# A change to a kernel

A Trainium2 kernel in raw Bass. Each change is traced through the code before it is run; then its result is given, and at the end why.

## The inputs

From the reference program:

~~~python
kernel_name = 'mk_gnn_preln_d4_gnn_r8_4cb9cf'
~~~

The reference program's inputs, by name, type and shape:

~~~text
x: float32 [1250, 512]
src: int32 [20000]
dst: int32 [20000]
edge_attr_8: float32 [20000, 8]
node_vec1: float32 [1250, 1]
L0_gnn_f_w1: float32 [64, 16]
L0_gnn_f_b1: float32 [16]
L0_gnn_f_w2: float32 [16, 16]
L0_gnn_f_b2: float32 [16]
L0_gnn_s1_w: float32 [4, 16, 512]
L0_gnn_s1_b: float32 [4, 512]
L0_gnn_b1_w: float32 [4, 16, 512]
L0_gnn_b1_b: float32 [4, 512]
L0_gnn_wq: float32 [4, 512, 512]
L0_gnn_bq: float32 [4, 512]
L0_gnn_wk: float32 [4, 512, 512]
L0_gnn_bk: float32 [4, 512]
L0_gnn_wv: float32 [4, 512, 512]
L0_gnn_bv: float32 [4, 512]
L0_gnn_wo: float32 [4, 512, 512]
L0_gnn_bo: float32 [4, 512]
L0_gnn_s2_w: float32 [4, 16, 512]
L0_gnn_s2_b: float32 [4, 512]
L0_gnn_b2_w: float32 [4, 16, 512]
L0_gnn_b2_b: float32 [4, 512]
L0_gnn_m_w1: float32 [4, 512, 512]
L0_gnn_m_b1: float32 [4, 512]
L0_gnn_m_w2: float32 [4, 512, 512]
L0_gnn_m_b2: float32 [4, 512]
L1_gnn_W1_0: float32 [512, 512]
L1_gnn_W1_1: float32 [512, 512]
L1_gnn_b1: float32 [512]
L1_gnn_gamma: float32 [512]
L1_gnn_beta: float32 [512]
L1_gnn_W2_0: float32 [512, 512]
L1_gnn_W2_1: float32 [512, 512]
L1_gnn_b2: float32 [512]
L2_gnn_Wq: float32 [512, 512]
L2_gnn_bq: float32 [512]
L2_gnn_Wk: float32 [512, 512]
L2_gnn_bk: float32 [512]
L2_gnn_Wv: float32 [512, 512]
L2_gnn_bv: float32 [512]
L2_gnn_Wo: float32 [512, 512]
L2_gnn_bo: float32 [512]
L2_gnn_ln_att_g: float32 [512]
L2_gnn_ln_att_b: float32 [512]
L2_gnn_ln_ff_g: float32 [512]
L2_gnn_ln_ff_b: float32 [512]
L2_gnn_W1: float32 [1024, 512]
L2_gnn_b1: float32 [1024]
L2_gnn_W2: float32 [512, 1024]
L2_gnn_b2: float32 [512]
L3_gnn_W1: float32 [512, 256]
L3_gnn_b1: float32 [256]
L3_gnn_W2: float32 [256, 512]
L3_gnn_b2: float32 [512]
~~~

## The kernel

This version passes the check below. Parts that the changes do not touch are left out, as marked.

~~~python
import numpy as np
import concourse.bass as bass
from concourse import mybir
# ... lines 4 to 9 stand in the diff
ACT = mybir.ActivationFunctionType
AX = mybir.AxisListType
N, D, E = 1250, 512, 20000
P, NT = 125, 10
KC = D // 128
EC = E // P
G = 8
NG = EC // G
BH = 8
LAYERS = 4
CHUNKS = [(0, 500), (500, 500), (1000, 250)]
# ... lines 21 to 24 left out
SK = 111
# ... lines 26 to 33 left out
class At:
    def __init__(self, base, per=0, layer=None):
        self.base, self.per, self.layer = base, per, layer
    def value(self, k):
        return self.base + k if self.layer is None else self.layer * self.per + (self.base + k)
def wait(eng, sem, at, k=0):
    if at.layer is not None:
        assert at.base + k > 0, "a loop's wait must be positive in its first turn"
    if at.base + k > 0:
        eng.wait_ge(sem, at.value(k))
def build(nc, A):
    ctx = ExitStack()
# ... lines 46 to 51 stand in the diff
            top[0] += words
            assert top[0] <= WORDS, top[0]
            return a
        def view(at, rows, *shape):
            ap = arena[0:rows, at:at + int(np.prod(shape))]
            if len(shape) == 2:
                ap = ap.rearrange("p (a b) -> p a b", a=shape[0])
            if len(shape) == 3:
                ap = ap.rearrange("p (a b c) -> p a b c", a=shape[0], b=shape[1])
            return ap
        aX, aV = region(NT * D), region(NT * D)
        aT1, aT2, aT3 = region(KC * N), region(KC * N), region(KC * N)
        aP, aPT, aLC = region(2 * N), region(2 * N), region(2 * N)
        aW = region(4 * KC * D)
        aR = region(BH * N)
        aO = region(D)
        SMALL = 1500
        X = view(aX, P, NT, D)
        V = view(aV, P, NT, D)
        T1 = view(aT1, 128, KC, N)
        T2 = view(aT2, 128, KC, N)
        T3 = view(aT3, 128, KC, N)
        H8 = view(aT2, 128, 2 * KC, N)
        DENSE = view(aT3, P, NT, N)
        LC = view(aLC, P, 2, N)
        PR = view(aP, P, 2, N)
        PT = view(aPT, P, 2, NT * P)
        W = view(aW, 128, 4, KC * D)
# ... lines 80 to 86 stand in the diff
        CWH, CWM = [view(r + k * D, SK, D).bitcast(BF16) for k in range(2)]; r += 2 * D
# ... lines 88 to 97 stand in the diff
            s[0] += int(np.prod(shape))
# ... lines 99 to 101 left out
        COLB, QBS = small(128, 12), small(128, 4)
# ... lines 103 to 107 left out
        BSEL = small(SK, 64).bitcast(BF16)[:, 0:P]
# ... lines 109 to 143 left out
        banks = ctx.enter_context(nc.psum_tensor("banks", [128, 8, 512], F32))
        def bank(b, rows=P, n=512):
            return banks[0:rows, b, 0:n]
# ... lines 147 to 163 left out
        names = """ends_in edges_in noise_in zero_ready cnt_zeroed neg_ready bia_cleared bia_cleared_late keyc_ready keyc_out keyb_in0 keyb_in1
            consts_ready gmax_ready gmax_all shift_ready exp_ready eq_ready eqd_ready grp_sum sums_out idx_ready
            counted lsum_ready lse_log lse_ready gathered mrg_diff mrg_exp mrg_log mrg_ready scattered
            lc_pre lc_log lc_ready phase_ready emb_ready emb_mm emb_act cond_mm cond_built cond_parts conds_clear
            conds_in cwr_in cws_ready
# ... lines 169 to 205 stand in the diff
        stage("dense", dense_in=16, dense_ready=NT)
        stage("prop1", grp_done=12, out_a=6, out_d=6)
# ... lines 208 to 221 stand in the diff
        stage("r3", w0_in=16, grp_done=NT, out_a=NT // 2, out_d=NT // 2)
        stage("ct", c_in0=8 * NT, c_in1=8 * NT, ct_done=NT, dense_ready=NT)
# ... lines 224 to 226 left out
        per = {n: sum(a.get(n, 0) for _, a in timeline[order.index("loop"):order.index("end")]) for n in names}
        def at(name, layer=None):
            k = order.index(name)
            inside = order.index("loop") < k < order.index("end")
            assert inside == (layer is not None), name
            def get(sem):
                base = sum(a.get(sem, 0) for _, a in timeline[:k])
                if inside:
                    return At(base, per[sem], layer)
                return At(base + (LAYERS - 1) * per[sem] * (k >= order.index("end")))
            return get
        def grp_free(eng, t, g, alternate=True):
            if g < 4:
                return
            if not alternate:
                wait(eng, S["out_a"], t("out_a"), g - 3)
            elif g % 2 == 0:
                wait(eng, S["out_a"], t("out_a"), (g - 4) // 2 + 1)
            else:
                wait(eng, S["out_d"], t("out_d"), (g - 4) // 2 + 1)
        @block.sync
        def _(sp):
            def load(dst, src, name):
                sp.dma_start(dst, src).then_inc(S[name], 16)
# ... lines 251 to 265 left out
            def loop_wait(name, at_, k=0):
                wait(sp, S[name], at_, k)
                sp.sem_inc(S["sp_passed"], 1)
# ... lines 269 to 282 left out
            for g in range(NG):
# ... lines 284 to 288 left out
                if g == 1:
# ... lines 290 to 292 left out
                    sp.wait_ge(S["neg_ready"], 1)
                if g >= 2:
# ... lines 295 to 323 stand in the diff
                    wait(sp, S["x_upd"], t("x_upd"), i - 1)
# ... lines 325 to 332 left out
            sp.wait_ge(S["dinv_ready"], 1)
            with nc.allow_non_contiguous_dma(reason="ten words of each partition, 5 KB in all"):
# ... lines 335 to 340 stand in the diff
                load(xs_rows[i], X[:, i, :], "x_saved")
            wait(sp, S["gb_used"], At(0), 1)
# ... lines 343 to 350 stand in the diff
            wait(sp, S["yT_out"], t("yT_out"))
            wait(sp, S["out_a"], t("out_a"))
            wait(sp, S["out_d"], t("out_d"))
            sp.wait_ge(S["scattered"], 16 * EC)
# ... lines 355 to 360 left out
            wait(sp, S["max_ready"], t("max_ready"), BH * NT)
            load(W[:, 3, :], A["w2"][3], "w3_in")
# ... lines 363 to 374 stand in the diff
            for i in range(NT):
                if i >= 2:
                    wait(sp, S["x_upd"], t("x_upd"), i - 1)
# ... lines 378 to 439 left out
        def _(v):
            mine = [0, None]
            def step(ins):
# ... lines 443 to 449 stand in the diff
                        o = v.bn_stats(BN[:, i, :], src[:, i, :])
# ... lines 451 to 463 left out
                for i in range(NT):
# ... lines 465 to 474 left out
                    else:
                        v.tensor_tensor(y, XN[:, i % 2, :], GB[:, 0, :], ALU.mult).then_inc(S["gate"], 1)
                        wait_gate()
                        if slope is None:
                            v.tensor_tensor(y, y, GB[:, 1, :], ALU.add).then_inc(S["y_ready"], 1)
                        else:
# ... lines 481 to 492 stand in the diff
                        o = v.tensor_tensor(dst[:, i, :], dst[:, i, :], bank(i % 4), ALU.add)
                    else:
                        o = v.tensor_copy(dst[:, i, :], bank(i % 4))
                    o.then_inc(S["x_upd"], 1)
# ... lines 497 to 502 stand in the diff
            def residual(t, stats=True):
                for i in range(NT):
                    wait(v, S[f"res_in{i % 2}"], t(f"res_in{i % 2}"), 16 * (i // 2 + 1))
                    v.tensor_tensor(X[:, i, :], X[:, i, :], Y[:, i % 2, :], ALU.add).then_inc(S["x_upd"], 1)
                    if i:
                        wait(v, S["x_upd"], t("x_upd"), i)
# ... lines 509 to 515 stand in the diff
                for j, (a, n) in enumerate(CHUNKS):
                    for which, dst in ((0, T2), (1, T3)):
                        for m in range(KC):
                            if g % 2:
                                wait(v, S["grp_done"], t("grp_done"), g + 1)
                                b = COLB[:, 4 * which + m:4 * which + m + 1]
                                if which == 0:
                                    o = v.tensor_scalar(dst[:, m, a:a + n], bank(g % 4, 128, n), b, scale, ALU.add, ALU.mult)
                                else:
# ... lines 525 to 543 stand in the diff
                    for m in range(chunks):
                        if g % 2:
                            wait(v, S["grp_done"], t("grp_done"), g + 1)
                            v.tensor_copy(dst[:, m, a:a + n], bank(g % 4, 128, n)).then_inc(S["out_d"], 1)
                        g += 1
# ... lines 549 to 557 left out
                v.scalar_tensor_tensor(dst, CWR, PARTM[:, 2:3], dst, ALU.mult, ALU.add).then_inc(S["cws_ready"], 1)
# ... lines 559 to 565 left out
                    v.tensor_scalar(c, c, float(2.0 ** -60), None, ALU.max).then_inc(S["lc_pre"], 1)
                else:
                    wait(v, S["lc_log"], t("lc_log"), i + 1)
                    v.scalar_tensor_tensor(c, c, 1.0e30, c, ALU.mult, ALU.min).then_inc(S["lc_ready"], 1)
# ... lines 570 to 579 left out
            def attention(t, heads, third):
# ... lines 581 to 604 left out
                def take_rows(i):
# ... lines 606 to 613 left out
                    v.tensor_tensor(OS.rearrange("p (h x) -> p h x", h=heads), bank(6 + i % 2).rearrange("p (h x) -> p h x", h=heads),
                                    rd.unsqueeze(2).to_broadcast([P, heads, D // heads]), ALU.mult).then_inc(S["o_ready"], 1)
                if not third:
# ... lines 617 to 623 stand in the diff
                        take_blocks(n - 1)
                    if n >= 2 and (n - 2) % heads == heads - 1:
                        take_rows((n - 2) // heads)
                    if not third and n < steps:
                        i, h = divmod(n, heads)
                        if 1 <= i < NT - 1 and h in (0, 2):
# ... lines 630 to 635 stand in the diff
            v.tensor_copy(DSTG, DSTJ)
            step(v.tensor_copy(KEYC, SRCJ))
            v.scalar_tensor_tensor(KEYC, KEYC, float(N), DSTG, ALU.mult, ALU.add).then_inc(S["keyc_ready"], 1)
# ... lines 639 to 733 left out
            step(v.scalar_tensor_tensor(tmp, tmp, BACK, attr, ALU.add, ALU.subtract))
# ... lines 735 to 740 stand in the diff
                t = at("n1", L)
                wait(v, S["xn_ready"], t("xn_ready"))
# ... lines 743 to 757 stand in the diff
            assert per_gates == GATES_PER_LAYER, per_gates
# ... lines 759 to 767 left out
            v.tensor_scalar(DINV, DEG, 1.0, None, ALU.max).then_inc(S["deg_clip"], 1)
            v.wait_ge(S["deg_sqrt"], 1)
            step(v.reciprocal(DINV, DINV))
            v.tensor_tensor(DINV, DINV, FLAG, ALU.mult).then_inc(S["dinv_ready"], 1)
# ... lines 772 to 775 left out
                v.scalar_tensor_tensor(DENSE[:, i, :], DENSE[:, i, :], DINV[:, i:i + 1], DINVB, ALU.mult, ALU.mult).then_inc(S["dense_ready"], 1)
            take_groups(at("prop1"), T2, KC)
            update(at("conv1"), V, add=False)
            norm(at("mid1"), V, "affine", dst=V, slope=0.01)
# ... lines 780 to 786 stand in the diff
                wait(v, S["xn_ready"], t("xn_ready"), i + 1 - NT)
# ... lines 788 to 799 stand in the diff
            residual(at("res2"))
# ... lines 801 to 804 left out
                v.tensor_scalar(V[:, g, 0:256], bank(g % 4, P, 256), 0.0, None, ALU.max).then_inc(S["out_d"], 1)
# ... lines 806 to 811 left out
                v.tensor_tensor(DENSE[:, i, i * P:(i + 1) * P], DENSE[:, i, i * P:(i + 1) * P], IDENT[0:P, 0:P], ALU.add).then_inc(S["dense_ready"], 1)
# ... lines 813 to 815 left out
            for i in range(NT):
                wait(v, S["upd_done"], t("upd_done"), i + 1)
                step(v.tensor_tensor(X[:, i, :], X[:, i, :], bank(i % 4), ALU.add))
                v.sem_inc(S["x_upd"], 1)
# ... lines 820 to 826 stand in the diff
                if kind == "relu":
# ... lines 828 to 837 left out
                for i in range(NT):
                    if i >= 2:
# ... lines 840 to 851 stand in the diff
                g = 0
                for j, (a, n) in enumerate(CHUNKS):
                    for which, dst in ((0, T2), (1, T3)):
                        for m in range(KC):
                            if g % 2 == 0:
                                wait(act, S["grp_done"], t("grp_done"), g + 1)
                                if which == 0:
                                    o = act.activation(dst[:, m, a:a + n], bank(g % 4, 128, n), ACT.Identity, bias=QBS[:, m:m + 1], scale=scale)
                                else:
                                    o = act.activation(dst[:, m, a:a + n], bank(g % 4, 128, n), ACT.Identity, bias=COLB[:, 4 + m:5 + m])
                                o.then_inc(S["out_a"], 1)
                            g += 1
                for i in range(NT):
                    if g % 2 == 0:
                        wait(act, S["grp_done"], t("grp_done"), g + 1)
                        act.activation(V[:, i, :], bank(g % 4), ACT.Copy).then_inc(S["out_a"], 1)
                    g += 1
            def take_groups(t, dst, chunks, func=ACT.Copy, cols=None, every=False):
                g = 0
                for j, (a, n) in enumerate(CHUNKS):
                    for m in range(chunks):
                        if g % 2 == 0 or every:
                            wait(act, S["grp_done"], t("grp_done"), g + 1)
                            if cols is None:
                                o = act.activation(dst[:, m, a:a + n], bank(g % 4, 128, n), func)
                            else:
# ... lines 878 to 883 stand in the diff
                    wait(act, S["lc_pre"], t("lc_pre"), i + 1)
                    act.activation(LC[:, i % 2, :], LC[:, i % 2, :], ACT.Ln).then_inc(S["lc_log"], 1)
# ... lines 886 to 893 left out
                for n in range(steps + 3):
# ... lines 895 to 900 left out
                    if n < steps:
# ... lines 902 to 905 left out
                        if heads == 4 and 1 <= i < NT - 1 and h == 1:
# ... lines 907 to 916 stand in the diff
            act.wait_ge(S["edges_in"], 16 * 3)
            act.activation(EX, ATTR, ACT.Exp, bias=SHIFT).then_inc(S["exp_ready"], 1)
            for j, (a, n) in enumerate(CHUNKS):
                act.wait_ge(S["emb_mm"], j + 1)
                act.activation(PHASE[0:CD, 1, a:a + n], bank(4 + j, CD, n), ACT.Silu, bias=FB[:, 0:1]).then_inc(S["emb_act"], 1)
# ... lines 922 to 945 stand in the diff
            norm(at("pre3"), X, "relu")
# ... lines 947 to 952 left out
        def _(pe):
# ... lines 954 to 980 left out
            def project(out, w, m, a, n, k=KC, width=D, src=T1):
                for c in range(k):
                    o = pe.matmul(out, w[:, c * width + m * 128:c * width + (m + 1) * 128], src[:, c, a:a + n], start=(c == 0), stop=(c == k - 1))
                return o
            def rows_of(out, i, parts, row, n=D):
                first = True
                for src, w, k in parts:
                    for c in range(k):
# ... lines 989 to 1011 stand in the diff
                per_chunk = 128 // dh
# ... lines 1013 to 1047 left out
                for n in range(steps + 2):
# ... lines 1049 to 1051 left out
                        turn_rows((n - 2) // heads)
                    if n < steps:
# ... lines 1054 to 1071 stand in the diff
                for j, (a, n) in enumerate(CHUNKS):
# ... lines 1073 to 1081 left out
            for g in range(NG):
# ... lines 1083 to 1092 left out
                if g == 0:
                    for j, (a, n) in enumerate(CHUNKS):
                        pe.wait_ge(S["emb_act"], j + 1)
                        pe.matmul(bank(4 + j, CD, n), FW2, PHASE[0:CD, 1, a:a + n], start=True, stop=True).then_inc(S["cond_mm"], 1)
            pe.wait_ge(S["sums_out"], NG)
            pe.wait_ge(S["conds_in"], 16 * (len(STACK) + 1))
# ... lines 1099 to 1119 stand in the diff
            wait(pe, S["x_upd"], t("x_upd"))
# ... lines 1121 to 1134 left out
            wait(pe, S["yT_out"], t("yT_out"))
            wait(pe, S["w2_in"], t("w2_in"), 16)
            wait(pe, S["w3_in"], t("w3_in"), 16)
# ... lines 1138 to 1144 stand in the diff
            wait(pe, S["cws_ready"], t("cws_ready"))
            wait(pe, S["oT_out"], t("oT_out"))
            wait(pe, S["t_out_d"], t("t_out_d"))
# ... lines 1148 to 1159 stand in the diff
            wait(pe, S["cws_ready"], t("cws_ready"))
            wait(pe, S["yT_out"], t("yT_out"))
# ... lines 1162 to 1188 left out
def kernel(**inputs):
# ... lines 1190 to 1194 left out
    def parts(w):
        *lead, k, m = w.shape
        w = w.reshape(*lead, k // 128, 128, m)
        return np.moveaxis(w, -3, -2).reshape(*lead, 128, k // 128 * m)
    def cols(b):
        return np.moveaxis(b.reshape(*b.shape[:-1], -1, 128), -1, -2)
    src, dst = f["src"].reshape(P, EC), f["dst"].reshape(P, EC)
    L0, L1, L2, L3 = (lambda n, k=k: f[f"L{k}_gnn_{n}"] for k in range(4))
    def stacked(weights=None, *biases):
# ... lines 1204 to 1207 left out
        row = np.concatenate(biases)
# ... lines 1209 to 1220 left out
    arr = {
        "x": f["x"],
        "src_pc": src, "dst_pc": dst,
        "src_cp": np.ascontiguousarray(src.T).reshape(P, EC), "dst_cp": np.ascontiguousarray(dst.T).reshape(P, EC),
# ... lines 1225 to 1231 stand in the diff
        "l1_gamma": L1("gamma").reshape(1, D), "l1_beta": L1("beta").reshape(1, D),
# ... lines 1233 to 1240 left out
    A = {k: nc.dram_tensor("in_" + k, a.shape, _mybir.dt.from_np(a.dtype), kind="ExternalInput").ap() for k, a in arr.items()}
    A["out"] = nc.dram_tensor("out", (N, D), _mybir.dt.float32, kind="ExternalOutput").ap()
# ... lines 1243 to 1245 left out
~~~

## The check

Each version is built for the chip and then run in the instruction-level simulator with its race detector on. The run must end, and the outputs must be finite and agree with the reference within bounds. A version can fail by a data race, a semaphore race, a deadlock, NaN or inf, wrong values, a read of memory that it has not written, or a refusal by the build. The simulator fills memory that was never written with NaN and refuses most reads of bytes that still belong to an earlier tile.

## Change 1, to the kernel above

~~~diff
--- before.py
+++ after.py
@@ -4,6 +4,7 @@
 from contextlib import ExitStack
 F32 = mybir.dt.float32
 BF16 = mybir.dt.bfloat16
+F32R = mybir.dt.float32r
 I32 = mybir.dt.int32
 U32 = mybir.dt.uint32
 ALU = mybir.AluOpType
@@ -46,6 +47,7 @@
     with ctx:
         WORDS = 53200
         arena = ctx.enter_context(nc.sbuf_tensor("arena", [128, WORDS], F32))
+        arena_start = nc.sbuf_base - 4 * WORDS
         top = [0]
         def region(words):
             a = top[0]
@@ -80,7 +82,7 @@
         BIA = [view(aLC, P, N, BH), view(aR, P, N, BH)]
         CR = view(aW + 2 * KC * D, P, 2, N)
         OS = view(aO, P, D)
-        r = aR
+        r = aR + 904
         CONDS = view(r, SK, N // 2).bitcast(BF16)
         DINVB = view(r, P, N); r += N // 2
         CWR = view(r, SK, 2 * D); r += 2 * D
@@ -88,10 +90,25 @@
         CWS = [view(r + k * D, SK, D).bitcast(BF16) for k in range(2)]; r += 2 * D
         XN = view(r, P, 2, D); r += 2 * D
         Y = view(r, P, 2, D); r += 2 * D
-        ATTR = view(r, P, EC * BH); r += EC * BH
-        GB = view(r, P, 2, D); r += 2 * D
+        ATTR = view(r, P, EC * BH)
+        GB = view(r, P, 2, D); r += EC * BH
         NEG = view(r, P, 625); r += 625
         assert r <= aR + BH * N
+        def part(name, at_, words):
+            first = at_ // 8 * 8
+            t = nc.alloc_sbuf_tensor_at(name, [128, at_ - first + words], F32R, offset=arena_start + 4 * first)
+            return t[:, at_ - first:at_ - first + words]
+        def by_chunk(ap):
+            return ap.rearrange("p (c n) -> p c n", c=KC)
+        T1P = [by_chunk(part("T1_high", aT1, KC * N)), by_chunk(part("T1_low", aW + 2 * KC * D, KC * N))]
+        T2P = [[part(f"T2_{which}_{c}", a + c * N, N) for c in range(KC)] for which, a in (("high", aT2), ("low", aT3))]
+        class Weight:
+            def __init__(self, name, raw, high):
+                self.raw = view(raw, 128, KC * D)
+                self.high, self.low = part(name + "_high", high, KC * D), part(name + "_low", raw, KC * D)
+        WQ, WK, WV = [Weight(n, a, a + KC * D) for n, a in (("WQ", aV), ("WK", aW), ("WV", aP))]
+        WO, WU, WD = WK, WQ, WV
+        WU2 = [Weight(f"WU{k}", aP + k * KC * D, aV + k * KC * D) for k in range(2)]
         s = [region(SMALL)]
         def small(rows, *shape):
             v = view(s[0], rows, *shape)
@@ -169,37 +186,37 @@
             x_in res_in0 res_in1 stats_ready std_ready rstd_ready xn_ready cond_ready y_ready yT_ready yT_out
             w0_in w1_in w2_in w3_in col_in gb_in gb_used qbs_ready grp_done out_a out_d upd_done x_upd
             lct_in0 lct_in1 bia_in0 bia_in1 s_done max_ready negmax p_ready t_done t_out_a t_out_d pv_done o_ready oT_done oT_out
-            deg_clip deg_sqrt dinv_ready dinv_out dinv_in dense_in dense_ready x_saved c_in0 c_in1 ct_done
+            deg_clip deg_sqrt dinv_ready dinv_out dinv_in dense_in dense_ready x_saved w4_in w5_in yT_hi oT_hi hi_ready w_ready c_in0 c_in1 ct_done
             final_ready final_out v_step gate sp_passed""".split()
         S = {n: ctx.enter_context(nc.semaphore(n)) for n in names}
         block = ctx.enter_context(nc.Block())
         timeline = []
         def stage(name, **adds):
             timeline.append((name, adds))
-        def norm_stage(name, kind, transposed=True, **more):
+        def norm_stage(name, kind, transposed=True, in_parts=False, **more):
             adds = dict(stats_ready=1, std_ready=1, rstd_ready=1, xn_ready=NT, **more)
             if kind != "relu":
                 adds.update(y_ready=NT)
             if kind == "cond":
                 adds.update(cond_ready=NT)
             if transposed:
-                adds.update(yT_ready=NT, yT_out=NT)
+                adds.update(yT_ready=NT, yT_out=NT, yT_hi=NT * in_parts)
             stage(name, **adds)
         def att_stage(name, heads, **more):
             n = heads * NT
             stage(name, s_done=n, max_ready=n, negmax=n, p_ready=n, t_done=n, t_out_a=n, t_out_d=n, pv_done=n,
                   o_ready=NT, oT_done=NT, oT_out=NT, **more)
-        stage("start", x_in=16 * NT, cws_ready=1)
+        stage("start", x_in=16 * NT, cws_ready=1, w0_in=16, w1_in=16, hi_ready=2, w_ready=2)
         norm_stage("pre0", "relu", transposed=False)
         stage("loop")
-        norm_stage("n1", "cond")
-        stage("qkv", w0_in=16, w1_in=16, w2_in=16, col_in=16, cws_ready=1, qbs_ready=1, grp_done=34, out_a=17, out_d=17)
-        att_stage("att", 4, lct_in0=8 * NT, lct_in1=8 * NT, lc_pre=NT, lc_log=NT, lc_ready=NT, gathered=16 * EC // LAYERS,
+        norm_stage("n1", "cond", in_parts=True)
+        stage("qkv", w2_in=16, hi_ready=1, w_ready=1, col_in=16, cws_ready=1, qbs_ready=1, grp_done=34, out_a=17, out_d=17)
+        att_stage("att", 4, w3_in=16, hi_ready=1, w_ready=1, oT_hi=NT, lct_in0=8 * NT, lct_in1=8 * NT, lc_pre=NT, lc_log=NT, lc_ready=NT, gathered=16 * EC // LAYERS,
                   mrg_diff=NG // LAYERS, mrg_exp=NG // LAYERS, mrg_log=NG // LAYERS, mrg_ready=NG // LAYERS)
-        stage("wo", w3_in=16, upd_done=NT, x_upd=NT)
-        norm_stage("n2", "cond")
-        stage("up", w0_in=16, cws_ready=1, grp_done=12, out_a=6, out_d=6)
-        stage("down", w1_in=16, upd_done=NT, x_upd=NT)
+        stage("wo", w4_in=16, w5_in=16, hi_ready=2, w_ready=2, upd_done=NT, x_upd=NT)
+        norm_stage("n2", "cond", in_parts=True)
+        stage("up", w1_in=16, hi_ready=1, w_ready=1, cws_ready=1, grp_done=12, out_a=12, out_d=12)
+        stage("down", w0_in=16, hi_ready=1, w_ready=1, upd_done=NT, x_upd=NT)
         stage("end")
         stage("res1", res_in0=8 * NT, res_in1=8 * NT, x_upd=NT)
         norm_stage("pre1", "relu")
@@ -208,14 +225,14 @@
         stage("conv1", w0_in=16, w1_in=16, upd_done=NT, x_upd=NT)
         norm_stage("mid1", "affine", gb_in=32)
         stage("prop2", grp_done=12, out_a=6, out_d=6)
-        stage("conv2", w2_in=16, w3_in=16, upd_done=NT, x_upd=NT)
+        stage("conv2", w0_in=16, w1_in=16, w2_in=32, w3_in=16, hi_ready=3, w_ready=3, upd_done=NT, x_upd=NT)
         norm_stage("pre2", "relu", transposed=False)
-        norm_stage("z1", "affine", gb_in=32, cws_ready=1)
-        stage("qkv2", w0_in=16, w1_in=16, w2_in=16, col_in=16, qbs_ready=1, grp_done=34, out_a=17, out_d=17)
+        norm_stage("z1", "affine", in_parts=True, gb_in=32, cws_ready=1)
+        stage("qkv2", col_in=16, qbs_ready=1, grp_done=34, out_a=17, out_d=17)
         att_stage("att2", BH, cws_ready=1, bia_in0=8 * NT, bia_in1=8 * NT)
-        stage("wo2", w3_in=16, upd_done=NT, x_upd=NT)
-        norm_stage("z2", "affine", gb_in=32, cws_ready=1)
-        stage("up2", w0_in=16, col_in=16, grp_done=24, out_a=24)
+        stage("wo2", w3_in=16, w0_in=16, hi_ready=2, w_ready=2, upd_done=NT, x_upd=NT)
+        norm_stage("z2", "affine", in_parts=True, gb_in=32, cws_ready=1)
+        stage("up2", col_in=16, grp_done=24, out_a=24)
         stage("down2", w2_in=16, upd_done=NT, x_upd=NT)
         stage("res2", res_in0=8 * NT, res_in1=8 * NT, x_upd=NT)
         norm_stage("pre3", "relu")
@@ -295,29 +312,36 @@
                     clear_biases(sp, CLEAR_STEP * (g - 2), CLEAR_STEP, "bia_cleared")
             sp.wait_ge(S["cnt_zeroed"], 16 * (NT + 1))
             sp.wait_ge(S["conds_in"], 16 * (len(STACK) + 1))
+            load(WK.raw, A["w0"][0, 1], "w1_in")
+            sp.wait_ge(S["lse_ready"], 1)
+            load(WQ.raw, A["w0"][0, 0], "w0_in")
             with sp.Fori(0, LAYERS) as L:
                 w0 = A["w0"][bass.ds(L, 1), :, :, :].rearrange("o m p x -> (o m) p x")
-                for k in range(3):
-                    load(W[:, k, :], w0[k], f"w{k}_in")
+                w0_next = A["w0"][bass.ds(L + 1, 1), :, :, :].rearrange("o m p x -> (o m) p x")
+                load(WV.raw, w0[2], "w2_in")
                 load(COLB, A["colb"][bass.ds(L, 1), :, :].rearrange("o p x -> (o p) x"), "col_in")
-                load(W[:, 3, :], w0[3], "w3_in")
                 loop_wait("cws_ready", at("n1", L)("cws_ready"))
                 load(CWR, A["cw"][bass.ds(L, 1), 1, :, :].rearrange("o p x -> (o p) x"), "cwr_in")
                 t = at("att", L)
                 sp.wait_ge(S["counted"], 16 * EC)
-                sp.wait_ge(S["lse_ready"], 1)
                 for i in range(NT):
                     if i >= 2:
                         loop_wait("max_ready", t("max_ready"), 4 * (i - 1))
                     load(LC[:, i % 2, :], cnt_rows[i], f"lct_in{i % 2}")
                     if i == 1:
                         loop_wait("grp_done", t("grp_done"))
-                        load(W[:, 0, :], w0[4], "w0_in")
-                        load(W[:, 1, :], w0[5], "w1_in")
+                        load(WO.raw, w0[3], "w3_in")
                         loop_wait("cws_ready", t("cws_ready"))
                         load(CWR, A["cw"][bass.ds(L + 1, 1), 0, :, :].rearrange("o p x -> (o p) x"), "cwr_in")
-                t = at("down", L)
-                loop_wait("x_upd", t("x_upd"), NT)
+                t = at("wo", L)
+                loop_wait("pv_done", t("pv_done"))
+                load(WU.raw, w0[4], "w4_in")
+                load(WD.raw, w0[5], "w5_in")
+                loop_wait("upd_done", t("upd_done"), NT)
+                load(WK.raw, w0_next[1], "w1_in")
+                loop_wait("grp_done", at("down", L)("grp_done"))
+                load(WQ.raw, w0_next[0], "w0_in")
+                loop_wait("x_upd", at("down", L)("x_upd"), NT)
             t = at("res1")
             for i in range(NT):
                 if i >= 2:
@@ -335,6 +359,10 @@
                 load(dinv_dram[:, :].rearrange("t p -> p t"), DINV, "dinv_out")
             sp.wait_ge(S["dinv_out"], 16)
             load(DINVB, dinv_dram[:, :].rearrange("(o t) p -> o (t p)", o=1).to_broadcast([P, N]), "dinv_in")
+            wait(sp, S["grp_done"], at("conv2")("grp_done"))
+            load(WK.raw, A["w2"][1], "w1_in")
+            load(WQ.raw, A["w2"][0], "w0_in")
+            load(WV.raw, A["w2"][2], "w2_in")
             t = at("pre2")
             wait(sp, S["x_upd"], t("x_upd"))
             for i in range(NT):
@@ -343,8 +371,6 @@
             load(CWR, A["later_rows"][0], "cwr_in")
             for k in range(2):
                 load(GB[:, k, :], A["l2_lnb"][k:k + 1, :].to_broadcast([P, D]), "gb_in")
-            for k in range(3):
-                load(W[:, k, :], A["w2"][k], f"w{k}_in")
             load(COLB[:, 0:8], A["l2_colb"], "col_in")
             t = at("att2")
             wait(sp, S["grp_done"], t("grp_done"))
@@ -363,12 +389,11 @@
             for k in range(2):
                 load(GB[:, k, :], A["l2_lnb"][2 + k:3 + k, :].to_broadcast([P, D]), "gb_in")
             load(COLB[:, 0:8], A["l2_b1"], "col_in")
-            load(W[:, 0:2, :].rearrange("p a b -> p (a b)"), A["l2_w1"], "w0_in")
+            wait(sp, S["pv_done"], t("pv_done"), BH * NT)
+            load(view(aP, 128, 2 * KC * D), A["l2_w1"], "w0_in")
+            load(W[:, 0:2, :].rearrange("p a b -> p (a b)"), A["l2_w2"], "w2_in")
             wait(sp, S["cws_ready"], at("wo2")("cws_ready"))
             load(CWR, A["later_rows"][2], "cwr_in")
-            t = at("z2")
-            wait(sp, S["upd_done"], t("upd_done"))
-            load(W[:, 2:4, :].rearrange("p a b -> p (a b)"), A["l2_w2"], "w2_in")
             t = at("res2")
             wait(sp, S["x_upd"], t("x_upd"))
             sp.wait_ge(S["x_saved"], 16 * NT)
@@ -443,7 +468,15 @@
                 mine[0] += 1
                 ins.then_inc(S["v_step"], 1)
                 v.wait_ge(S["v_step"], mine[0] if mine[1] is None else mine[1] * V_LOOP_STEPS + mine[0])
-            def norm(t, src, kind, dst=None, slope=None, source=None):
+            def low_T(t, i, name="yT"):
+                wait(v, S[name + "_hi"], t(name + "_hi"), i + 1)
+                cols = slice(i * P, (i + 1) * P)
+                b = banks[0:128, (4 if name == "yT" else 6) + i % 2, 0:500].rearrange("p (c x) -> p c x", c=KC)
+                v.tensor_tensor(T1P[1][:, :, cols], b, T1P[0][:, :, cols].bitcast(F32), ALU.subtract).then_inc(S[name + "_out"], 1)
+            def low_part(w, t, k):
+                wait(v, S["hi_ready"], t("hi_ready"), k + 1)
+                v.tensor_tensor(w.low, w.raw, w.high.bitcast(F32), ALU.subtract).then_inc(S["w_ready"], 1)
+            def norm(t, src, kind, dst=None, slope=None, source=None, in_parts=False):
                 if source is not None:
                     v.wait_ge(S["x_in"], 16 * NT)
                     for i in range(NT):
@@ -481,12 +514,17 @@
                             v.tensor_tensor(y, y, GB[:, 1, :], ALU.add).then_inc(S["gate"], 1)
                             wait_gate()
                             v.scalar_tensor_tensor(y, y, slope, y, ALU.mult, ALU.max).then_inc(S["y_ready"], 1)
+                    if in_parts and i >= 2:
+                        low_T(t, i - 2)
+                if in_parts:
+                    low_T(t, NT - 2)
+                    low_T(t, NT - 1)
             gates = [0]
             GATES_PER_LAYER = 2 * NT
             def wait_gate():
                 gates[0] += 1
                 v.wait_ge(S["gate"], gates[0] if mine[1] is None else mine[1] * GATES_PER_LAYER + gates[0])
-            def update(t, dst, add=True, stats=True):
+            def update(t, dst, add=True, stats=True, split_after={}):
                 for i in range(NT):
                     wait(v, S["upd_done"], t("upd_done"), i + 1)
                     if add:
@@ -497,6 +535,8 @@
                     if stats and i:
                         wait(v, S["x_upd"], t("x_upd"), i)
                         v.bn_stats(BN[:, i - 1, :], dst[:, i - 1, :])
+                    if i in split_after:
+                        low_part(split_after[i], t, list(split_after).index(i))
                 if stats:
                     wait(v, S["x_upd"], t("x_upd"), NT)
                     step(v.bn_stats(BN[:, NT - 1, :], dst[:, NT - 1, :]))
@@ -509,7 +549,7 @@
                         v.bn_stats(BN[:, i - 1, :], X[:, i - 1, :])
                 wait(v, S["x_upd"], t("x_upd"), NT)
                 step(v.bn_stats(BN[:, NT - 1, :], X[:, NT - 1, :]))
-            def qkv(t, scale):
+            def qkv(t, scale, values=None):
                 wait(v, S["col_in"], t("col_in"), 16)
                 v.tensor_scalar(QBS, COLB[:, 0:4], scale, None, ALU.mult).then_inc(S["qbs_ready"], 1)
                 g = 0
@@ -525,19 +565,22 @@
                                     o = v.tensor_scalar(dst[:, m, a:a + n], bank(g % 4, 128, n), b, None, ALU.add)
                                 o.then_inc(S["out_d"], 1)
                             g += 1
+                    if j == 0 and values is not None:
+                        low_part(values, t, 0)
                 for i in range(NT):
                     if g % 2:
                         wait(v, S["grp_done"], t("grp_done"), g + 1)
                         v.tensor_copy(V[:, i, :], bank(g % 4)).then_inc(S["out_d"], 1)
                     g += 1
-            def up(t, cols):
+            def up(t, next_keys):
                 g = 0
                 for j, (a, n) in enumerate(CHUNKS):
                     for m in range(KC):
-                        if g % 2:
-                            wait(v, S["grp_done"], t("grp_done"), g + 1)
-                            v.tensor_scalar(T2[:, m, a:a + n], bank(g % 4, 128, n), cols[:, m:m + 1], 0.0, ALU.add, ALU.max).then_inc(S["out_d"], 1)
+                        wait(v, S["out_a"], t("out_a"), g + 1)
+                        v.tensor_tensor(T2P[1][m][:, a:a + n], T3[:, m, a:a + n], T2P[0][m][:, a:a + n].bitcast(F32), ALU.subtract).then_inc(S["out_d"], 1)
                         g += 1
+                    if j == 0:
+                        low_part(next_keys, t, 0)
             def take_groups(t, dst, chunks):
                 g = 0
                 for j, (a, n) in enumerate(CHUNKS):
@@ -617,7 +660,7 @@
                     for part in range(2):
                         for i in range(2):
                             log_counts(t, i, part)
-                for n in range(steps + 2):
+                for n in range(steps + (2 if third else 4)):
                     if n < steps:
                         scores_max(n)
                     if 1 <= n <= steps:
@@ -630,6 +673,10 @@
                             log_counts(t, i + 1, h // 2)
                         if n % 8 in (3, 6):
                             merge(t, n // 8, n % 8 // 4)
+                        if n == 13:
+                            low_part(WO, t, 0)
+                    if not third and n >= 4 and (n - 4) % heads == heads - 1:
+                        low_T(t, (n - 4) // heads, "oT")
             v.memset(ZERO, 0.0).then_inc(S["zero_ready"], 1)
             v.memset(EPSC, EPS)
             v.wait_ge(S["ends_in"], 16 * 2)
@@ -735,6 +782,8 @@
             step(v.tensor_scalar(CNT, NGRP, 1.5, None, ALU.is_ge))
             step(v.tensor_tensor(tmp, tmp, CNT.unsqueeze(2).to_broadcast([P, EC, BH]), ALU.mult))
             v.tensor_tensor(attr, attr, tmp, ALU.add).then_inc(S["lse_ready"], 1)
+            low_part(WK, at("start"), 0)
+            low_part(WQ, at("start"), 1)
             start_steps, start_gates = mine[0], gates[0]
             with v.Fori(0, LAYERS) as L:
                 mine[1] = L
@@ -743,15 +792,15 @@
                 for i in range(NT):
                     o = v.bn_stats(BN[:, i, :], X[:, i, :])
                 step(o)
-                norm(t, X, "cond")
-                qkv(at("qkv", L), 128.0 ** -0.5)
+                norm(t, X, "cond", in_parts=True)
+                qkv(at("qkv", L), 128.0 ** -0.5, values=WV)
                 split(CWS[1], cwr("qkv", L))
                 attention(at("att", L), 4, False)
-                update(at("wo", L), X)
-                norm(at("n2", L), X, "cond")
-                up(at("up", L), COLB[:, 8:12])
+                update(at("wo", L), X, split_after={4: WU, 6: WD})
+                norm(at("n2", L), X, "cond", in_parts=True)
+                up(at("up", L), WK)
                 split(CWS[0], cwr("up", L))
-                update(at("down", L), X, stats=False)
+                update(at("down", L), X, stats=False, split_after={5: WQ})
                 wait(v, S["x_upd"], at("down", L)("x_upd"), NT)
                 per_steps, per_gates = mine[0] - start_steps, gates[0] - start_gates
             assert per_steps == V_LOOP_STEPS, per_steps
@@ -780,7 +829,7 @@
             wait(v, S["y_ready"], at("mid1")("y_ready"), NT)
             v.sem_inc(S["gb_used"], 1)
             take_groups(at("prop2"), T2, KC)
-            update(at("conv2"), X)
+            update(at("conv2"), X, split_after={2: WK, 4: WQ, 6: WV})
             norm(at("pre2"), X, "relu")
             t = at("z1")
             for i in range(NT):
@@ -788,12 +837,12 @@
                 o = v.bn_stats(BN[:, i, :], X[:, i, :])
             step(o)
             split(CWS[1], cwr("z1"))
-            norm(t, X, "affine")
+            norm(t, X, "affine", in_parts=True)
             qkv(at("qkv2"), 0.125)
             attention(at("att2"), BH, True)
             split(CWS[0], cwr("att2"))
-            update(at("wo2"), X)
-            norm(at("z2"), X, "affine")
+            update(at("wo2"), X, split_after={5: WU2[0], 7: WU2[1]})
+            norm(at("z2"), X, "affine", in_parts=True)
             split(CWS[1], cwr("z2"))
             update(at("down2"), X, stats=False)
             wait(v, S["x_upd"], at("down2")("x_upd"), NT)
@@ -820,7 +869,10 @@
                 v.scalar_tensor_tensor(X[:, i, :], GB[:, 0, :], DEG1[:, i:i + 1], X[:, i, :], ALU.mult, ALU.add).then_inc(S["final_ready"], 1)
         @block.scalar
         def _(act):
-            def norm(t, src, kind, dst=None, transposed=True):
+            def high_part(w, name, t, k):
+                wait(act, S[name], t(name), k)
+                act.activation(w.high, w.raw, ACT.Copy).then_inc(S["hi_ready"], 1)
+            def norm(t, src, kind, dst=None, transposed=True, in_parts=False):
                 wait(act, S["stats_ready"], t("stats_ready"), 1)
                 act.activation(STD, VARC, ACT.Sqrt).then_inc(S["std_ready"], 1)
                 wait(act, S["rstd_ready"], t("rstd_ready"), 1)
@@ -840,12 +892,13 @@
                         wait(act, S["y_ready"], t("y_ready"), i - 1)
                     act.activation(XN[:, i % 2, :], src[:, i, :], ACT.Identity, bias=NMR[:, i:i + 1], scale=RSTD[:, i:i + 1]).then_inc(S["xn_ready"], 1)
                     if i >= 2:
-                        take_T(t, i - 2)
-                take_T(t, NT - 2)
-                take_T(t, NT - 1)
-            def take_T(t, i):
+                        take_T(t, i - 2, in_parts)
+                take_T(t, NT - 2, in_parts)
+                take_T(t, NT - 1, in_parts)
+            def take_T(t, i, in_parts=False):
                 wait(act, S["yT_ready"], t("yT_ready"), i + 1)
-                act.activation(T1[:, :, i * P:(i + 1) * P], banks[0:128, 4 + i % 2, 0:500].rearrange("p (c x) -> p c x", c=KC), ACT.Copy).then_inc(S["yT_out"], 1)
+                dst, done = (T1P[0], "yT_hi") if in_parts else (T1, "yT_out")
+                act.activation(dst[:, :, i * P:(i + 1) * P], banks[0:128, 4 + i % 2, 0:500].rearrange("p (c x) -> p c x", c=KC), ACT.Copy).then_inc(S[done], 1)
             def qkv(t, scale):
                 wait(act, S["col_in"], t("col_in"), 16)
                 wait(act, S["qbs_ready"], t("qbs_ready"), 1)
@@ -878,6 +931,16 @@
                                 o = act.activation(dst[:, m, a:a + n], bank(g % 4, 128, n), func, bias=cols[:, m:m + 1])
                             o.then_inc(S["out_a"], 1)
                         g += 1
+            def hidden(t, cols):
+                g = 0
+                for j, (a, n) in enumerate(CHUNKS):
+                    for m in range(KC):
+                        wait(act, S["grp_done"], t("grp_done"), g + 1)
+                        act.activation(T3[:, m, a:a + n], bank(g % 4, 128, n), ACT.Relu, bias=cols[:, m:m + 1])
+                        act.activation(T2P[0][m][:, a:a + n], bank(g % 4, 128, n), ACT.Relu, bias=cols[:, m:m + 1]).then_inc(S["out_a"], 1)
+                        g += 1
+                    if j == 0:
+                        high_part(WK, "w1_in", t, 16)
             def attention(t, heads):
                 steps = heads * NT
                 def log_counts(i):
@@ -907,10 +970,13 @@
                             log_counts(i + 1)
                         if heads == 4 and n % 8 == 5:
                             merge(n // 8)
+                        if heads == 4 and n == 12:
+                            high_part(WO, "w3_in", t, 16)
                     if n >= 3 and (n - 3) % heads == heads - 1:
                         i = (n - 3) // heads
                         wait(act, S["oT_done"], t("oT_done"), i + 1)
-                        act.activation(T1[:, :, i * P:(i + 1) * P], banks[0:128, 6 + i % 2, 0:500].rearrange("p (c x) -> p c x", c=KC), ACT.Copy).then_inc(S["oT_out"], 1)
+                        dst, done = (T1P[0], "oT_hi") if heads == 4 else (T1, "oT_out")
+                        act.activation(dst[:, :, i * P:(i + 1) * P], banks[0:128, 6 + i % 2, 0:500].rearrange("p (c x) -> p c x", c=KC), ACT.Copy).then_inc(S[done], 1)
             act.wait_ge(S["phase_ready"], 1)
             act.activation(PHASE[:, 0, :], PHASE[:, 0, :], ACT.Sin).then_inc(S["emb_ready"], 1)
             act.wait_ge(S["shift_ready"], 1)
@@ -922,24 +988,37 @@
             norm(at("pre0"), X, "relu", dst=X, transposed=False)
             act.wait_ge(S["lsum_ready"], 1)
             act.activation(TMP, TMP, ACT.Ln).then_inc(S["lse_log"], 1)
+            t = at("start")
+            high_part(WK, "w1_in", t, 16)
+            high_part(WQ, "w0_in", t, 16)
             with act.Fori(0, LAYERS) as L:
-                norm(at("n1", L), X, "cond")
+                norm(at("n1", L), X, "cond", in_parts=True)
+                high_part(WV, "w2_in", at("qkv", L), 16)
                 qkv(at("qkv", L), 128.0 ** -0.5)
                 attention(at("att", L), 4)
-                norm(at("n2", L), X, "cond")
-                take_groups(at("up", L), T2, KC, ACT.Relu, COLB[:, 8:12])
+                high_part(WU, "w4_in", at("wo", L), 16)
+                high_part(WD, "w5_in", at("wo", L), 16)
+                norm(at("n2", L), X, "cond", in_parts=True)
+                hidden(at("up", L), COLB[:, 8:12])
+                high_part(WQ, "w0_in", at("down", L), 16)
             norm(at("pre1"), X, "relu", dst=V)
             act.wait_ge(S["deg_clip"], 1)
             act.activation(DINV, DINV, ACT.Sqrt).then_inc(S["deg_sqrt"], 1)
             take_groups(at("prop1"), T2, KC)
             norm(at("mid1"), V, "affine")
             take_groups(at("prop2"), T2, KC)
+            t = at("conv2")
+            high_part(WK, "w1_in", t, 16)
+            high_part(WQ, "w0_in", t, 16)
+            high_part(WV, "w2_in", t, 32)
             act.wait_ge(S["x_saved"], 16 * NT)
             norm(at("pre2"), X, "relu", dst=X, transposed=False)
-            norm(at("z1"), X, "affine")
+            norm(at("z1"), X, "affine", in_parts=True)
             qkv(at("qkv2"), 0.125)
             attention(at("att2"), BH)
-            norm(at("z2"), X, "affine")
+            for w in WU2:
+                high_part(w, "w0_in", at("wo2"), 16)
+            norm(at("z2"), X, "affine", in_parts=True)
             t = at("up2")
             wait(act, S["col_in"], t("col_in"), 16)
             take_groups(t, H8, 2 * KC, ACT.Silu, COLB[:, 0:8], every=True)
@@ -989,23 +1068,39 @@
                         pe.matmul(out, src[:, c, i * P:(i + 1) * P], w[:, c * n:(c + 1) * n], start=first, stop=False)
                         first = False
                 return pe.matmul(out, BSEL, row, start=False, stop=True)
+            def project_parts(out, weights, m, a, n, width=D):
+                for c in range(KC):
+                    w, at_ = (weights[0], c) if len(weights) == 1 else (weights[c // 2], c % 2)
+                    cols = slice(at_ * width + m * 128, at_ * width + (m + 1) * 128)
+                    pe.matmul(out, w.high[:, cols], T1P[0][:, c, a:a + n], start=(c == 0), stop=False)
+                    pe.matmul(out, w.high[:, cols], T1P[1][:, c, a:a + n], start=False, stop=False)
+                    o = pe.matmul(out, w.low[:, cols], T1P[0][:, c, a:a + n], start=False, stop=(c == KC - 1))
+                return o
+            def rows_of_parts(out, i, src, w, row):
+                for c in range(KC):
+                    high, low = [x[c][:, i * P:(i + 1) * P] if isinstance(x, list) else x[:, c, i * P:(i + 1) * P] for x in src]
+                    cols = slice(c * D, (c + 1) * D)
+                    pe.matmul(out, high, w.high[:, cols], start=(c == 0), stop=False)
+                    pe.matmul(out, high, w.low[:, cols], start=False, stop=False)
+                    pe.matmul(out, low, w.high[:, cols], start=False, stop=False)
+                return pe.matmul(out, BSEL, row, start=False, stop=True)
             def T1_chunk(t, name, j):
                 a, n = CHUNKS[j]
                 wait(pe, S["yT_out"], t("yT_out"), (a + n) // P - NT)
-            def qkv(t, row):
+            def qkv(t, row, values):
+                wait(pe, S["w_ready"], t("w_ready"))
                 g = 0
                 for j, (a, n) in enumerate(CHUNKS):
                     T1_chunk(t, "yT_out", j)
-                    for which in (0, 1):
-                        wait(pe, S[f"w{which}_in"], t(f"w{which}_in"), 16)
+                    for w in (WQ, WK):
                         for m in range(KC):
                             grp_free(pe, t, g)
-                            project(bank(g % 4, 128, n), W[:, which, :], m, a, n).then_inc(S["grp_done"], 1)
+                            project_parts(bank(g % 4, 128, n), [w], m, a, n).then_inc(S["grp_done"], 1)
                             g += 1
-                wait(pe, S["w2_in"], t("w2_in"), 16)
+                wait(pe, S["w_ready"], values)
                 for i in range(NT):
                     grp_free(pe, t, g)
-                    rows_of(bank(g % 4), i, [(T1, W[:, 2, :], KC)], row).then_inc(S["grp_done"], 1)
+                    rows_of_parts(bank(g % 4), i, T1P, WV, row).then_inc(S["grp_done"], 1)
                     g += 1
             def attention(t, heads):
                 dh, steps = D // heads, heads * NT
@@ -1054,18 +1149,23 @@
                         turn(n)
                     if 1 <= n <= steps:
                         product(n - 1)
+            def update_parts(t, src, w, row):
+                for i in range(NT):
+                    if i >= 4:
+                        wait(pe, S["x_upd"], t("x_upd"), i - 3)
+                    rows_of_parts(bank(i % 4), i, src, w, row).then_inc(S["upd_done"], 1)
             def update(t, parts, row):
                 for i in range(NT):
                     if i >= 4:
                         wait(pe, S["x_upd"], t("x_upd"), i - 3)
                     rows_of(bank(i % 4), i, parts, row).then_inc(S["upd_done"], 1)
-            def groups(t, w, chunks, k=KC, width=D, alternate=True):
+            def groups(t, w, chunks, width=D):
                 g = 0
                 for j, (a, n) in enumerate(CHUNKS):
                     T1_chunk(t, "yT_out", j)
                     for m in range(chunks):
-                        grp_free(pe, t, g, alternate)
-                        project(bank(g % 4, 128, n), w, m, a, n, width=width).then_inc(S["grp_done"], 1)
+                        grp_free(pe, t, g, alternate=False)
+                        project_parts(bank(g % 4, 128, n), w, m, a, n, width=width).then_inc(S["grp_done"], 1)
                         g += 1
             def propagate(t, chunks):
                 g = 0
@@ -1099,21 +1199,22 @@
             pe.wait_ge(S["consts_ready"], 2)
             with pe.Fori(0, LAYERS) as L:
                 cond_norm(at("n1", L), CWS[0])
-                qkv(at("qkv", L), CWS[0][:, 0:D])
+                t = at("qkv", L)
+                w = t("w_ready")
+                qkv(t, CWS[0][:, 0:D], At(w.base + 1, w.per, L))
                 attention(at("att", L), 4)
                 t = at("wo", L)
-                wait(pe, S["w3_in"], t("w3_in"), 16)
+                wait(pe, S["w_ready"], t("w_ready"))
                 wait(pe, S["oT_out"], t("oT_out"))
                 wait(pe, S["t_out_d"], t("t_out_d"))
-                update(t, [(T1, W[:, 3, :], KC)], CWS[0][:, D:2 * D])
+                update_parts(t, T1P, WO, CWS[0][:, D:2 * D])
                 cond_norm(at("n2", L), CWS[1])
-                wait(pe, S["w0_in"], at("up", L)("w0_in"), 16)
-                groups(at("up", L), W[:, 0, :], KC)
+                wait(pe, S["w_ready"], at("up", L)("w_ready"))
+                groups(at("up", L), [WU], KC)
                 t = at("down", L)
-                wait(pe, S["w1_in"], t("w1_in"), 16)
                 wait(pe, S["out_a"], t("out_a"))
                 wait(pe, S["out_d"], t("out_d"))
-                update(t, [(T2, W[:, 1, :], KC)], CWS[1][:, 0:D])
+                update_parts(t, T2P, WD, CWS[1][:, 0:D])
             transposes(at("pre1"), V, "xn_ready")
             t = at("prop1")
             wait(pe, S["dense_ready"], t("dense_ready"))
@@ -1138,7 +1239,7 @@
             update(t, [(T1, W[:, 2, :], KC), (T2, W[:, 3, :], KC)], CWS[0][:, D:2 * D])
             transposes(at("z1"), None, "y_ready")
             wait(pe, S["cws_ready"], at("qkv2")("cws_ready"))
-            qkv(at("qkv2"), CWS[1][:, 0:D])
+            qkv(at("qkv2"), CWS[1][:, 0:D], at("qkv2")("w_ready"))
             attention(at("att2"), BH)
             t = at("wo2")
             wait(pe, S["w3_in"], t("w3_in"), 16)
@@ -1148,12 +1249,12 @@
             update(t, [(T1, W[:, 3, :], KC)], CWS[0][:, 0:D])
             transposes(at("z2"), None, "y_ready")
             t = at("up2")
-            wait(pe, S["w0_in"], t("w0_in"), 16)
-            groups(t, W[:, 0:2, :].rearrange("p a b -> p (a b)"), 2 * KC, width=2 * D, alternate=False)
+            wait(pe, S["w_ready"], t("w_ready"))
+            groups(t, WU2, 2 * KC, width=2 * D)
             t = at("down2")
             wait(pe, S["w2_in"], t("w2_in"), 16)
             wait(pe, S["out_a"], t("out_a"))
-            update(t, [(H8, W[:, 2:4, :].rearrange("p a b -> p (a b)"), 2 * KC)], CWS[0][:, D:2 * D])
+            update(t, [(H8, W[:, 0:2, :].rearrange("p a b -> p (a b)"), 2 * KC)], CWS[0][:, D:2 * D])
             transposes(at("pre3"), None, "xn_ready")
             t = at("r3")
             wait(pe, S["w0_in"], t("w0_in"), 16)
@@ -1225,7 +1326,7 @@
         "edge_attr": f["edge_attr_8"].reshape(P, EC * BH),
         "noise": f["node_vec1"].reshape(1, N),
         "f_w1": L0("f_w1"), "f_w2": L0("f_w2"), "f_b": np.stack([L0("f_b1"), L0("f_b2")], 1),
-        "w0": np.stack([parts(L0(n)) for n in ("wq", "wk", "wv", "wo", "m_w1", "m_w2")], 1),
+        "w0": np.concatenate([np.stack([parts(L0(n)) for n in ("wq", "wk", "wv", "wo", "m_w1", "m_w2")], 1), np.zeros((1, 6, 128, KC * D), np.float32)]),
         "colb": np.concatenate([cols(L0(n)) for n in ("bq", "bk", "m_b1")], 2),
         "cw": cw, "later_rows": later, "part_mask": part_mask,
         "w1": np.stack([parts(L1(n)) for n in ("W1_0", "W1_1", "W2_0", "W2_1")]),
~~~

### Trace

1. The hunks, in order.
- Header: F32R and `arena_start`.
- Regions: `r = aR + 904`; GB moves onto ATTR; `part` lays F32R tensors over the arena; T1P, T2P, WQ/WK/WV with aliases WO/WU/WD, and WU2.
- Semaphores and stages: w4_in, w5_in, yT_hi, oT_hi, hi_ready, w_ready. `conv2` now has `w0_in=16, w1_in=16, w2_in=32, w3_in=16`.
- SP: weight loads move. WK and WQ come before the loop, WV at loop start, WO/WU/WD inside, next WK/WQ at the end. conv2 loads come before `pre2`, and l2_w1/l2_w2 after `pv_done`.
- Vector: `low_T`, `low_part`, `up` by subtraction, `split_after`.
- Scalar: `high_part`, `take_T` into T1P, `hidden`.
- PE: `project_parts`, `rows_of_parts`, `update_parts`, waits on w_ready.
- Host: w0 gains a fifth, zero layer.

2. Arena. aX=0, aV=5120, aT1=10240, aT2=15240, aT3=20240, aP=25240, aPT=27740, aLC=30240, aW=32740, aR=40932, aO=50932, small=51444, end 52944, under 53200. T1_low starts at aW+4096=36836 and takes 5000 words, to 41836, which is exactly aR+904. WK with its high part is aW..aW+4096, WQ is 4096 of V's 5120 words, and WV is 25240..29336, below LC. From 904, the printed pieces are 625 + five of 1024 + 1280 + 625, giving 8554 of 10000. The layout closes.

3. Does GB on ATTR destroy live data? ATTR is 160*8=1280 words; GB covers 0..1023, which is columns 0..127, groups 0..15 of 8 columns. Merging runs five groups a layer, so layer 3 has groups 15..19. The scatter lines are left out. Nothing printed shows a fault.

4. Weight parts in the loop. Scalar order: WK, WQ; then per layer WV, WO, WU, WD, WK, WQ. Vector low order is the same, with stage counts 1 (qkv), 1 (att), 2 (wo), 1 (up), 1 (down), making 6 per layer after 2 at start. In `up` at L=0, w1_in has base 16 and waits 32: the start load plus the one after `upd_done` NT. At L=3 `w0_next` reads index 4, the zero layer. In-range, closed.

5. Overwrites. Is V written over WQ too early? V tiles are taken at g=24 and later, after `grp_done` 25, and PE issues all 24 q/k projections first; the Trainium skill states that matmuls complete in program order. WU into aV and WD into aP wait `loop_wait("pv_done", t("pv_done"))` with t = wo, so all 40 products are done. WO waits for all qkv groups, next WK for `upd_done` NT, next WQ for the up groups. Each load is ordered behind its readers.

6. Transposes. For tile i Scalar copies the high part and raises yT_hi; Vector then reads the same bank and raises yT_out. The two engines never read the bank at once, and PE's reuse wait on yT_out covers both. Vector's iteration i takes tile i-2, which needs Scalar's `take_T(i-2)`, whose waits concern y_ready i-1 and an earlier transpose. For i=2, tile 0 needs nothing later than tile 1's y. No cycle is visible.

7. `hidden`: two activations read bank g%4, and only the second increments out_a. Scalar's queue is strict FIFO. The same-engine form (`v.tensor_copy(DSTG, DSTJ)` followed by a `step` on the next copy) shows the builder's intent, but the ordering rests on in-order completion, a small residual doubt. PE waits out_a g-3; Vector reads only SBUF. T3 and T2P low share bytes, written in place by a subtraction.

8. Operands. PE writes fp32 into PSUM with F32R pairs plus one bf16 BSEL matmul in the same group. `start` is true only at the first. The parts are written as F32R by Scalar and Vector. The Trainium skill gives no size rule for fp32r that 125 stationary columns break.

9. WU2. Raw halves at aP and aP+2048, high halves at aV and aV+2048; two chunks of width 1024 each, indexed `c // 2`, `c % 2`. l2_w1 is loaded after the last `pv_done` of att2. l2_w2 goes to aW..aW+4096, where BIA was, also after that wait. T1_low in z2 overlaps W[:, 3], but z2 needs statistics from all of wo2. Closed.

10. The conv2 loads. New SP lines: `wait(sp, S["grp_done"], at("conv2")("grp_done"))`, then `load(WK.raw, A["w2"][1], "w1_in")`, `load(WQ.raw, ..., "w0_in")`, `load(WV.raw, A["w2"][2], "w2_in")`. Memory: prop2's last matmul has read V, and conv1's W[:, 0:2] is dead. WK's and WQ's previous semaphore values were consumed by PE at conv1, before prop2. Is the same true of w2_in?

11. PE's conv2 sequence is `wait(pe, S["yT_out"], ...)`, `wait(pe, S["w2_in"], t("w2_in"), 16)`, `wait(pe, S["w3_in"], t("w3_in"), 16)`, then `update(t, [(T1, W[:, 2, :], KC), (T2, W[:, 3, :], KC)], ...)` directly. It comes after prop2's matmuls. So W[:, 2, :]'s own load, whose line is left out, is first awaited here, as far as printed. Its 16 and WV's 16 both belong to stage conv2, as `w2_in=32` says.

12. SP is released by prop2's `grp_done`, which PE raises before the w2_in wait. Hence at the time of that wait WV's load may be in flight, and nothing printed proves that W[:, 2]'s load has finished before WV's is issued. With B the base, the wait for B+16 can be met by some increments of each. The Trainium skill's DMA page says that two DMAs in flight sharing a semaphore allow just this, and that issue order is not completion order. Before the change the next load on w2_in came after `x_upd` of conv2, so after PE's wait.

13. Can another edge order it? x_saved, dinv_in and gb_in concern other transfers, and a wait for w3_in also comes after. Scalar's wait for 32 is safe but does not guard PE's. In time W[:, 2] probably lands long before, so values would be right; the ordering is still missing.

14. Weighing: layout, counts and the loop's buffer reuse hold on the printed lines. The one open fault is step 12, a wait for 16 that increments of two transfers can meet. A detector that asks for order rather than luck should report a semaphore race; a left-out wait is the main way for it to pass.

Verdict before the run: it fails with a semaphore race (chance of passing: 27 in 100).

### Result

The version failed with a semaphore race.

~~~text
SemaphoreRace: SP (I-348) increments semaphore 159:w2_in from 80 to 96 and is not ordered after PE (I-11457)'s wait for it >= 80, which can be met by SP (I-339) (incremented it to 80) and also by this update: on hardware the wait may pass after either.
~~~

## Trying a fix

Step 12 found this fault: SP I-348 is WV's load, taking w2_in from 80 to 96, I-339 is the load of W[:, 2, :] to 80, and PE I-11457 is conv2's wait for 80. WV's load needs another semaphore; w4_in is idle after the loop.

~~~diff
--- before.py
+++ after.py
@@ -226,5 +226,5 @@
         norm_stage("mid1", "affine", gb_in=32)
         stage("prop2", grp_done=12, out_a=6, out_d=6)
-        stage("conv2", w0_in=16, w1_in=16, w2_in=32, w3_in=16, hi_ready=3, w_ready=3, upd_done=NT, x_upd=NT)
+        stage("conv2", w0_in=16, w1_in=16, w2_in=16, w3_in=16, w4_in=16, hi_ready=3, w_ready=3, upd_done=NT, x_upd=NT)
         norm_stage("pre2", "relu", transposed=False)
         norm_stage("z1", "affine", in_parts=True, gb_in=32, cws_ready=1)
@@ -363,5 +363,5 @@
             load(WK.raw, A["w2"][1], "w1_in")
             load(WQ.raw, A["w2"][0], "w0_in")
-            load(WV.raw, A["w2"][2], "w2_in")
+            load(WV.raw, A["w2"][2], "w4_in")
             t = at("pre2")
             wait(sp, S["x_upd"], t("x_upd"))
@@ -1011,5 +1011,5 @@
             high_part(WK, "w1_in", t, 16)
             high_part(WQ, "w0_in", t, 16)
-            high_part(WV, "w2_in", t, 32)
+            high_part(WV, "w4_in", t, 16)
             act.wait_ge(S["x_saved"], 16 * NT)
             norm(at("pre2"), X, "relu", dst=X, transposed=False)
~~~

WV's load no longer touches w2_in, so only the load of W[:, 2, :] meets PE's wait for 80. On w4_in the loop leaves 64, and Scalar waits for 80. down2 now starts from 80 on w2_in and waits for 96; its load follows att2's last pv_done, long after PE's wait. The counts close. The main risk is a later fault hidden by this one, in z1, att2 or the reused weight buffers. Chance of passing: 80 in 100.

The patched version passed the check.

The run confirms that w4_in takes WV's load off PE's wait and that the counts close; the patched version was not run on a chip. It cures the fault, adds no wait and keeps the early load. That I-339 loads `W[:, 2, :]` is inferred from the counts, as its line is left out. An SP wait for conv2's first `upd_done` before WV's load would likely also do.

## Why change 1 failed

The rule comes from the message and from the Trainium skill's DMA page: two DMAs in flight on one semaphore let a wait for the earlier one's count pass before the earlier has landed, unless the second is issued after the wait or after the earlier one's full count has arrived. Before the change, the next w2_in load stood behind `wait(sp, S["x_upd"], t("x_upd"))` for all of conv2. A chip could multiply by stale weights; this was not run.

The trace in hindsight. The forecast was right. Steps 10 to 12 decided it, by following what releases SP and then which loads can meet PE's wait. The base left as B is 64, the loop's 4 × 16. Steps 3, 6 and 10 rested in part on left-out lines: the scatter, PE's transposes and conv1's waits. Step 7 called the reliance on in-order completion of Scalar's two activations a small doubt; the patched version keeps that code, so the simulator accepts it, which settles nothing about a chip. Step 13's remark that values would probably be right is a guess, not run.

To carry over. When a load is moved earlier onto a semaphore that an earlier load still uses, check that the awaiting engine has passed its wait for the first load, or that the first load's full count has arrived, before the second is issued; a release from work that precedes the wait does not show it.
